# A change to a kernel

A Trainium2 kernel in raw Bass for eight cores. Each change is traced through the code before it is run; then its result is given, and at the end why.

## The inputs

From the reference program:

~~~python
kernel_name = 'mk_sandwich_d1_jaxref_4096_1839da'
def setup_inputs(seed: int = 0):
    np.random.seed(seed)
    _w = jnp.asarray
    def _L0_attn_setup():
        import math
        import jax, jax.numpy as jnp
        import numpy as np
        NUM_HEADS = 32
        HIDDEN = 4096
        HEAD_DIM = HIDDEN // NUM_HEADS
        NEG_INF = -1e+30
        def _alibi_slopes(n: int) -> jnp.ndarray:
            cp2 = 2 ** math.floor(math.log2(n))
            base = 2.0 ** (-2.0 ** (-(math.log2(cp2) - 3)))
            slopes = base ** np.arange(1, cp2 + 1, dtype=np.float64)
            if cp2 != n:
                extra_base = 2.0 ** (-2.0 ** (-(math.log2(2 * cp2) - 3)))
                rem = min(cp2, n - cp2)
                extra = extra_base ** np.arange(1, 1 + 2 * rem, 2, dtype=np.float64)
                slopes = np.concatenate([slopes, extra])
            return jnp.asarray(slopes, dtype=jnp.float32)
        key = jax.random.key(seed)
        k1, k2, k3 = jax.random.split(key, 3)
        B, S = (2, 2048)
        hidden_states = jax.random.normal(k1, (B, S, HIDDEN), dtype=jnp.float32)
        Wqkv = jax.random.normal(k2, (HIDDEN, NUM_HEADS * HEAD_DIM + 2 * HEAD_DIM), dtype=jnp.float32) * 0.02
        Wo = jax.random.normal(k3, (HIDDEN, HIDDEN), dtype=jnp.float32) * 0.02
        return {'hidden_states': hidden_states, 'Wqkv': Wqkv, 'Wo': Wo}
    _L0_attn_in = _L0_attn_setup()
    def _L0_ffn_setup():
        import jax, jax.numpy as jnp
        import numpy as np
        import math
        D = 4096
        TOKENS = (4, 2048)
        P = 0.8
        def conn_dense(kernel, x):
            w = jnp.where(kernel, jnp.asarray(1.0, x.dtype), jnp.asarray(-1.0, x.dtype))
            return x @ w
        def ei_dense(x, kernel, scale, p):
            in_dim = x.shape[-1]
            ne = round(in_dim * p)
            x_exc = x[..., :ne]
            x_inh = x[..., ne:]
            xx = jnp.concatenate([x_exc, -p / (1.0 - p) * x_inh], axis=-1)
            return scale * conn_dense(kernel, xx)
        key = jax.random.key(seed)
        ks = jax.random.split(key, 4)
        x = jax.random.normal(ks[0], (*TOKENS, D), dtype=jnp.float32)
        k0 = jax.random.bernoulli(ks[1], 0.5, (D, D))
        k1 = jax.random.bernoulli(ks[2], 0.5, (D, D))
        k2 = jax.random.bernoulli(ks[3], 0.5, (D, D))
        s = jnp.asarray(1.0 / math.sqrt(D), dtype=jnp.float32)
        return {'x': x, 'k0': k0, 's0': s, 'k1': k1, 's1': s, 'k2': k2, 's2': s}
    _L0_ffn_in = _L0_ffn_setup()
    _d = {
        "L0_attn_hidden_states": _L0_attn_in["hidden_states"],
        "L0_attn_Wqkv": _L0_attn_in["Wqkv"],
        "L0_attn_Wo": _L0_attn_in["Wo"],
        "L0_ffn_k0": _L0_ffn_in["k0"],
        "L0_ffn_s0": _L0_ffn_in["s0"],
        "L0_ffn_k1": _L0_ffn_in["k1"],
        "L0_ffn_s1": _L0_ffn_in["s1"],
        "L0_ffn_k2": _L0_ffn_in["k2"],
        "L0_ffn_s2": _L0_ffn_in["s2"],
    }
    _x0 = _d["L0_attn_hidden_states"]
    _d["L0_attn_hidden_states"] = jax.random.normal(jax.random.fold_in(jax.random.key(seed), 1), (8, 2048, 4096), dtype=_x0.dtype)
    del _x0
    return _d
~~~

## The kernel

This version passes the check below. Parts that the changes do not touch are left out, as marked.

~~~python
import math
import contextlib
import numpy as np
import ml_dtypes
import concourse.bass as bass
import concourse.mybir as mybir
from concourse.bass_utils import run_bass_kernel_spmd
F32 = mybir.dt.float32
BF16 = mybir.dt.bfloat16
U8 = mybir.dt.uint8
AF = mybir.ActivationFunctionType
ALU = mybir.AluOpType
D = 4096
S = 2048
NH = 32
HD = 128
NE = 3277
TB = 512
NB = 4
EPS = 1e-5
SCALE = float(np.float32(HD ** -0.5))
NEG = -1e30
# ... lines 23 to 29 stand in the diff
    return [float(np.float32(base ** (h + 1))) for h in range(NH)]
SLOPES = _slopes()
def _tier(h):
    if h < 4:
        return 64
    if h < 8:
        return 128
    if h < 12:
        return 256
    return 512
def _subtiles(h, qq, kt):
    qs = max(0, kt * 128 - qq * 512)
    T = _tier(h)
    qg0 = qq * 512 + qs
    qg_end = (qq + 1) * 512
    subs = []
    q = qg0
    while q < qg_end:
        q_hi = min(qg_end, (q // T + 1) * T)
        subs.append((q - qg0, q_hi - q, kt * 128 - (q_hi - 1)))
        q = q_hi
    return qs, 512 - qs, subs
def _plan_ebias():
    cols = {}
    for h in range(NH):
        for qq in range(4):
            for kt in range(4 * qq + 4):
                for _, _, delta in _subtiles(h, qq, kt)[2]:
                    cols.setdefault((h, delta), len(cols))
    tab = np.zeros((128, max(1, len(cols))), dtype=np.float32)
    p = np.arange(128, dtype=np.float64)
    for (h, delta), c in cols.items():
        tab[:, c] = (SLOPES[h] * (p + delta)).astype(np.float32)
    return cols, tab
EB_COLS, EB_TAB = _plan_ebias()
ORDER = [("qkv", 0), ("wo", 0),
         ("qkv", 1), ("f1", 0), ("f2", 0), ("f3", 0), ("wo", 1),
         ("qkv", 2), ("f1", 1), ("f2", 1), ("f3", 1), ("wo", 2),
         ("qkv", 3), ("f1", 2), ("f2", 2), ("wo", 3), ("f3", 2),
         ("f1", 3), ("f2", 3), ("f3", 3)]
LN_AT = {("wo", 0): [(0, 1)], ("qkv", 1): [(1, 0)], ("wo", 1): [(0, 2)],
         ("qkv", 2): [(1, 1)], ("wo", 2): [(0, 3)], ("qkv", 3): [(1, 2)],
         ("f3", 2): [(1, 3)]}
LN2_AT = {("wo", 1): 0, ("wo", 2): 1, ("f1", 3): 2}
ATT_AT = {("f1", 0): 1, ("f1", 1): 2, ("f1", 2): 3}
QKV_ORDER = [32, 33] + list(range(32))
NTILES = {"qkv": 34, "wo": 32, "f1": 32, "f2": 32, "f3": 32}
BASE, AFFB, EVAB, EVDB = {}, {}, {}, {}
_n = _a = _ea = _ed = 0
for _st in ORDER:
    BASE[_st], AFFB[_st], EVAB[_st], EVDB[_st] = _n, _a, _ea, _ed
    _n += NTILES[_st[0]]
    _a += 32 if _st[0] in ("f1", "f2", "f3") else 0
    _ea += NTILES[_st[0]] if _st[0] in ("qkv", "wo", "f3") else 0
    _ed += 32 if _st[0] in ("f1", "f2") else 0
NT_ALL = _n
LNI = {(0, 0): 0}
for _st in ORDER:
    for _l in LN_AT.get(_st, []):
        LNI[_l] = len(LNI)
XUSE = [(0, 0, tl) for tl in range(4)]
for _st in ORDER:
    if _st in LN2_AT:
        XUSE += [(2, LN2_AT[_st], tl) for tl in range(4)]
    for _k, _i in LN_AT.get(_st, []):
        XUSE += [(_k, _i, tl) for tl in range(4)]
XUSE += [(2, 3, tl) for tl in range(4)]
XI = {use: n for n, use in enumerate(XUSE)}
N1 = {use: n for n, use in enumerate([x for x in XUSE if x[0] == 1])}
N2 = {use: n for n, use in enumerate([x for x in XUSE if x[0] == 2])}
RQ = {}
for _tl in range(4):
    RQ["x", 0, 0, _tl] = len(RQ)
for _st in ORDER:
    if _st[0] == "qkv" and _st[1] > 0:
        RQ["y", _st[1] - 1] = len(RQ)
    if _st == ("f3", 2):
        RQ["y", 3] = len(RQ)
    if _st in LN2_AT:
        RQ["f", LN2_AT[_st]] = len(RQ)
    for _k, _i in LN_AT.get(_st, []):
        for _tl in range(4):
            RQ["x", _k, _i, _tl] = len(RQ)
RQ["f", 3] = len(RQ)
# ... lines 114 to 129 stand in the diff
    ATT_BASE[_i] = _j
    _j += len(att_steps(_i))
def diag_count(i):
    return sum(NH * 4 for _ in range(i))
def t_slots(stage):
    if stage in LN2_AT:
        return [15 + 5 * tl for tl in range(4)], [13 + 5 * tl for tl in range(4)]
    return [6 + 6 * tl for tl in range(4)], [4 + 6 * tl for tl in range(4)]
def build_program():
    nc = bass.Bass("TRN2", target_bir_lowering=False)
    x_h = nc.dram_tensor("x", [S, D], F32, kind="ExternalInput").ap()
    wq_h = nc.dram_tensor("wq", [34, 128, D], F32, kind="ExternalInput").ap()
    wo_h = nc.dram_tensor("wo", [32, 128, D], F32, kind="ExternalInput").ap()
    k_h = [nc.dram_tensor(f"k{n}", [32, 128, D], U8, kind="ExternalInput").ap()
# ... lines 144 to 150 stand in the diff
    eb_h = nc.dram_tensor("ebias", [128, EB_TAB.shape[1]], F32,
                          kind="ExternalInput").ap()
    x1_h = nc.dram_tensor("x1sp", [S, D], F32, kind="Internal").ap()
    out_h = nc.dram_tensor("out", [S, D], F32, kind="ExternalOutput").ap()
    ctx = contextlib.ExitStack()
    def sbt(name, shape, dt):
        return ctx.enter_context(nc.sbuf_tensor(name, shape, dt))
    Xb = sbt("Xb", [128, 32 * TB], BF16)
    Qb = sbt("Qb", [128, 32 * TB], BF16)
# ... lines 160 to 174 stand in the diff
    sv1 = sbt("sv1", [1, 4], F32)
    svec = sbt("svec", [128, 12], F32)
    cst = sbt("cst", [128, 2], F32)
    bnx = sbt("bnx", [128, 8, 6], F32)
    mvx = sbt("mvx", [128, 2, 2], F32)
    lnx = sbt("lnx", [128, 4], F32)
    rsx = sbt("rsx", [128, 2], F32)
    bny = sbt("bny", [128, 4, 8, 6], F32)
    mvy = sbt("mvy", [128, 4, 2], F32)
    rsy = sbt("rsy", [128, 4], F32)
    c1 = sbt("c1", [128, 4, 4], F32)
    bnf = sbt("bnf", [128, 4, 8, 6], F32)
    mvf = sbt("mvf", [128, 4, 2], F32)
    rsf = sbt("rsf", [128, 4], F32)
    cc = sbt("cc", [128, 4], F32)
    cm = sbt("cm", [128, 4], F32)
# ... lines 191 to 197 stand in the diff
    sIni = sem("sIni")
    sW = [sem(f"sW{n}") for n in range(NS)]
    sAff = sem("sAff")
    sTile = sem("sTile")
    sEvA = sem("sEvA")
    sEvD = sem("sEvD")
    sST = sem("sST")
# ... lines 205 to 210 stand in the diff
    sZN = sem("sZN")
    sTr = sem("sTr")
    sTev = sem("sTev")
    sXL = [sem("sXL0"), sem("sXL1")]
    sX1 = sem("sX1")
    sX1S = [sem("sX1S0"), sem("sX1S1")]
    sO2 = sem("sO2")
    sOUT = [sem("sOUT0"), sem("sOUT1")]
    def fm(buf, c):
        return buf[:, c * TB:(c + 1) * TB]
    def tm(buf, tl, lo, hi):
        return buf[:, tl * D + lo:tl * D + hi]
    def t_dst(buf, r, tl):
        return buf[:, :].rearrange("p (c n) -> p c n", n=TB)[
            :, r * 8:r * 8 + 8, tl * 128:(tl + 1) * 128]
    LN_DST = {0: Xb, 1: Vx}
    def ln_dst(kind, i):
        return Qb if (kind, i) == (1, 3) else LN_DST[kind]
    class Once:
        def __init__(self, e):
            self.e = e
            self.seen = {}
        def wait_ge(self, s, v):
            if v > self.seen.get(id(s), 0):
                self.seen[id(s)] = v
                self.e.wait_ge(s, v)
    with ctx:
# ... lines 238 to 256 stand in the diff
                v.tensor_scalar(svec[:, 4:6], svec[:, 0:2], 2.0, None, ALU.mult)
                v.tensor_scalar(svec[:, 6:7], svec[:, 2:3], 1.0, None, ALU.mult)
                v.tensor_scalar(svec[:, 7:9], svec[:, 0:2], 2.0 * EI, None, ALU.mult)
        with nc.Block() as blk:
            @blk.gpsimd
            def _(gp):
                for stage in ORDER:
                    kind, i = stage
                    for p in range(NTILES[kind]):
                        n = BASE[stage] + p
                        if kind == "qkv":
                            src = wq_h[QKV_ORDER[p]]
                        elif kind == "wo":
                            src = wo_h[p]
                        else:
                            src = k_h[("f1", "f2", "f3").index(kind)][p]
                        if n >= NS:
                            gp.wait_ge(sTile, n - NS + 1)
                        gp.dma_start(out=wst[:, n % NS, :], in_=src
# ... lines 276 to 279 left out
            def _(sy):
                for u, use in enumerate(XUSE):
                    kind, i, tl = use
                    row = i * TB + tl * 128
                    src = x1_h if kind == 2 else x_h
                    for hf in range(2):
# ... lines 286 to 293 left out
                        sy.dma_start(out=xf[:, hf * 2048:(hf + 1) * 2048],
                                     in_=src[row:row + 128,
# ... lines 296 to 308 left out
                                         in_=xf[:, hf * 2048:(hf + 1) * 2048]
                                         ).then_inc(sOUT[hf], 16)
            @blk.tensor
            def _(t):
                tw = Once(t)
                free = {}
                def bank(b):
                    if b in free:
                        tw.wait_ge(*free[b])
                    return pb[b]
                def weight(stage, p):
                    n = BASE[stage] + p
                    if stage[0] in ("f1", "f2", "f3"):
                        tw.wait_ge(sAff, AFFB[stage] + p + 1)
# ... lines 323 to 349 stand in the diff
                    h, kt = steps[j]
                    qs, wd, _ = _subtiles(h, i, kt)
                    g = ATT_BASE[i] + j
                    tw.wait_ge(sEvA, EVAB["qkv", i] + 2 + h + 1)
                    bank(S0 + g % 2)
                    t.matmul(pb[S0 + g % 2][:, 0:wd],
                             KT[:, kt * 128:(kt + 1) * 128],
                             Qb[:, h * TB + qs:(h + 1) * TB],
                             start=True, stop=True).then_inc(sST, 1)
                    free[S0 + g % 2] = (sEXP, g + 1)
                def transposes(kind, i, tl):
                    L = 4 * LNI[kind, i] + tl
                    tw.wait_ge(sZN, L + 1)
                    for r in range(4):
                        b = T0 + r % 2
                        bank(b)
                        for c in range(8):
                            m = t.transpose(pt[b][:, c, :],
                                            zn[:, (r * 8 + c) * 128:
                                               (r * 8 + c + 1) * 128], idt[:])
                        m.then_inc(sTr, 1)
                        free[b] = (sTev, 4 * L + r + 1)
                def beside(stage, p):
                    for kind, i in LN_AT.get(stage, []):
                        for tl, slot in enumerate(t_slots(stage)[0]):
                            if slot == p:
                                transposes(kind, i, tl)
                def feature_major(stage, src, due, ai, off, fo):
                    kind, i = stage
                    for p in range(NTILES[kind]):
                        w = weight(stage, p)
                        b = (BASE[stage] + p) % 2
                        bank(b)
                        if fo == 33 and p == 1:
                            for tl in range(4):
                                for c in range(32):
                                    m = t.matmul(
                                        pb[b][:, tl * 128:(tl + 1) * 128],
                                        src[:, c * TB + tl * 128:
                                            c * TB + tl * 128 + 128],
                                        w[:, c * 128:(c + 1) * 128],
                                        start=(c == 0), stop=(c == 31))
                        else:
                            for c in range(32):
                                if kind == "f2" and p == 0 and c >= 29:
                                    tw.wait_ge(sEvD, EVDB["f1", i] + c + 1)
                                m = t.matmul(pb[b][:, :],
                                             w[:, c * 128:(c + 1) * 128],
# ... lines 398 to 407 stand in the diff
                        else:
                            free[b] = (sEvD, EVDB[stage] + p + 1)
                        beside(stage, p)
                def token_major(stage, src):
                    kind, i = stage
                    for s in range(8):
                        for g in range(4):
                            p = 4 * s + g
# ... lines 416 to 422 stand in the diff
                                b = (4 * s + tl) % 6
                                if g == 0:
                                    bank(b)
                                for ii in range(8):
                                    c = g * 8 + ii
                                    m = t.matmul(
                                        pb[b][:, :],
                                        src[:, c * TB + tl * 128:
                                            c * TB + tl * 128 + 128],
                                        w[:, ii * 512:(ii + 1) * 512],
                                        start=(c == 0), stop=(c == 31))
# ... lines 434 to 461 stand in the diff
                        token_major(stage, Vx)
            @blk.vector
            def _(v):
                vw = Once(v)
                done = {"aff": 0}
                def affine_to(kidx):
                    while done["aff"] < kidx:
                        a = done["aff"]
                        st = [x for x in ORDER if x[0] in ("f1", "f2", "f3")
                              and AFFB[x] <= a < AFFB[x] + 32][0]
                        n = BASE[st] + a - AFFB[st]
                        vw.wait_ge(sW[n % NS], 16 * (n // NS + 1))
                        v.tensor_scalar(wst[:, n % NS, :], wst[:, n % NS, :],
                                        2.0, -1.0, ALU.mult, ALU.add
# ... lines 476 to 486 left out
                def normalise(use):
                    kind, i, tl = use
                    L = 4 * LNI[kind, i] + tl
                    vw.wait_ge(sRs, RQ["x", kind, i, tl] + 1)
                    if L > 0:
                        vw.wait_ge(sTr, 4 * L)
                    v.tensor_scalar(zn[:, :], xf[:, :], mvx[:, L % 2, 0:1],
                                    rsx[:, L % 2:L % 2 + 1],
                                    ALU.subtract, ALU.mult).then_inc(sZN, 1)
                def ln0(i):
                    for tl in range(4):
                        use = (0, i, tl)
                        vw.wait_ge(sXL[0], 16 * (XI[use] + 1))
                        vw.wait_ge(sXL[1], 16 * (XI[use] + 1))
# ... lines 501 to 504 left out
                def ln1(i):
                    vw.wait_ge(sRs, RQ["y", i] + 1)
                    v.scalar_tensor_tensor(c1[:, i, :], mvy[:, :, 0], -1.0,
                                           rsy[:, :], ALU.mult, ALU.mult)
                    for tl in range(4):
                        use = (1, i, tl)
                        for hf in range(2):
                            vw.wait_ge(sXL[hf], 16 * (XI[use] + 1))
                            lo, hi = hf * 2048, (hf + 1) * 2048
                            v.scalar_tensor_tensor(
                                xf[:, lo:hi], tm(Ub, tl, lo, hi),
                                rsy[:, tl:tl + 1], xf[:, lo:hi],
                                ALU.mult, ALU.add).then_inc(sX1, 1)
# ... lines 518 to 523 left out
                def ln2(i):
                    vw.wait_ge(sRs, RQ["f", i] + 1)
                    v.scalar_tensor_tensor(cm[:, :], mvf[:, :, 0], -1.0,
                                           rsf[:, :], ALU.mult, ALU.mult)
# ... lines 528 to 530 left out
                    for tl in range(4):
                        for hf in range(2):
                            vw.wait_ge(sXL[hf], 16 * (XI[2, i, tl] + 1))
                            lo, hi = hf * 2048, (hf + 1) * 2048
                            v.scalar_tensor_tensor(
                                xf[:, lo:hi], tm(Xb, tl, lo, hi),
                                rsf[:, tl:tl + 1], xf[:, lo:hi],
                                ALU.mult, ALU.add)
                            v.drain()
                            v.tensor_scalar(xf[:, lo:hi], xf[:, lo:hi],
                                            cc[:, tl:tl + 1], None, ALU.add
                                            ).then_inc(sO2, 1)
                            yield
                def att_mask(i, j):
                    steps = att_steps(i)
                    if j < len(steps):
                        h, kt = steps[j]
                        g = ATT_BASE[i] + j
                        if kt >= 4 * i:
                            vw.wait_ge(sST, g + 1)
                            v.tensor_tensor(pb[S0 + g % 2][:, 0:128],
                                            pb[S0 + g % 2][:, 0:128],
# ... lines 553 to 566 stand in the diff
                    ps = pb[(BASE[stage] + p) % 2]
                    if p < 26:
                        m = v.tensor_scalar(fm(dst, p), ps[:, :],
                                            svec[:, 4 + layer:5 + layer], 0.0,
                                            ALU.mult, ALU.max)
                        if p == 25:
                            v.drain()
                            m = v.tensor_scalar(fm(dst, p), fm(dst, p), cs[:, 0:1],
                                                None, ALU.mult)
                    else:
                        m = v.tensor_scalar(fm(dst, p), ps[:, :],
                                            svec[:, 7 + layer:8 + layer], 0.0,
                                            ALU.mult, ALU.min)
                    m.then_inc(sEvD, 1)
                def slice_stats(stage, s, src, st):
                    for tl in range(4):
                        vw.wait_ge(sEvA, EVAB[stage] + 4 * s + tl + 1)
                        v.bn_stats(st[:, tl, s, :], tm(src, tl, s * 512, (s + 1) * 512))
                def whole_stats(st, mv):
                    v.drain()
                    for tl in range(4):
                        m = v.bn_aggr(mv[:, tl, :],
                                      st[:, tl, :, :].rearrange("p a b -> p (a b)"))
# ... lines 590 to 609 stand in the diff
                        dst = Ub if kind == "f1" else Vx
                        affine_to(AFFB[stage] + 2)
# ... lines 612 to 627 stand in the diff
                        if stage in LN2_AT:
                            sides.append(ln2(LN2_AT[stage]))
                        for k, li in LN_AT.get(stage, []):
                            sides.append(ln0(li) if k == 0 else ln1(li))
                        if kind == "f3":
                            affine_to(AFFB[stage] + 2)
                        for s in range(8):
                            for g in range(4):
                                if kind == "f3":
                                    affine_to(min(AFFB[stage] + 4 * s + g + 3,
                                                  AFFB[stage] + 32))
                                if g == 1 and s > 0:
                                    slice_stats(stage, s - 1, src, st)
                                p = 4 * s + g
# ... lines 642 to 644 left out
                                for side in sides:
                                    if next(side, 1) is None:
                                        break
                        for side in sides:
                            for _ in side:
                                pass
                        slice_stats(stage, 7, src, st)
                        whole_stats(st, mv)
                for _ in ln2(3):
                    pass
            @blk.scalar
            def _(s):
                sw = Once(s)
                def rstd(key, var, dst):
# ... lines 659 to 662 left out
                    s.activation(dst, lnx[:, 0:n], AF.Exp, scale=cst[:, 1:2]
# ... lines 664 to 668 left out
                def t_evac(kind, i, tl):
                    L = 4 * LNI[kind, i] + tl
                    for r in range(4):
                        sw.wait_ge(sTr, 4 * L + r + 1)
                        s.activation(t_dst(ln_dst(kind, i), r, tl),
                                     pt[T0 + r % 2][:, :, :], AF.Identity
                                     ).then_inc(sTev, 1)
                def beside(stage, p):
                    for kind, i in LN_AT.get(stage, []):
# ... lines 678 to 682 left out
                                rstd_row(kind, i, tl)
                def exps(i, j):
                    h, kt = att_steps(i)[j]
                    qs, wd, subs = _subtiles(h, i, kt)
                    g = ATT_BASE[i] + j
                    sw.wait_ge(sST, g + 1)
                    if kt >= 4 * i:
                        sw.wait_ge(sMSK, diag_count(i) + 4 * h + kt - 4 * i + 1)
                    sw.wait_ge(sPV, g - 3)
                    for off, w, delta in subs:
                        col = EB_COLS[h, delta]
                        m = s.activation(PT[:, g % 4, off:off + w],
                                         pb[S0 + g % 2][:, off:off + w],
                                         AF.Exp, bias=eb[:, col:col + 1], scale=SCALE)
                    m.then_inc(sEXP, 1)
# ... lines 698 to 711 stand in the diff
                            if p == 0:
                                m = s.activation(KT[:, i * TB:(i + 1) * TB],
# ... lines 714 to 720 stand in the diff
                                m = s.activation(fm(Qb, p - 2), ps[:, :], AF.Identity)
                            m.then_inc(sEvA, 1)
                            if p == 0 and i > 0:
                                rstd(("y", i - 1), mvy[:, :, 1], rsy[:, :])
                            beside(stage, p)
                        if i == 0:
                            for j in range(120, 128):
                                exps(0, j)
# ... lines 729 to 742 stand in the diff
                            for g in range(4):
                                p = 4 * sl + g
                                if g == 3:
                                    sw.wait_ge(sTile, BASE[stage] + p + 1)
                                    for tl in range(4):
                                        b = (4 * sl + tl) % 6
                                        if kind == "wo":
                                            m = s.activation(
                                                tm(dst, tl, sl * 512, sl * 512 + 512),
                                                pb[b][:, :], AF.Identity)
                                        else:
                                            m = s.activation(
                                                tm(dst, tl, sl * 512, sl * 512 + 512),
                                                pb[b][:, :], AF.Identity,
                                                scale=svec[:, 6:7])
                                        m.then_inc(sEvA, 1)
                                if p == 0 and stage in LN2_AT:
                                    rstd(("f", LN2_AT[stage]), mvf[:, :, 1], rsf[:, :])
                                if p == 0 and stage == ("f3", 2):
                                    rstd(("y", 3), mvy[:, :, 1], rsy[:, :])
                                beside(stage, p)
                rstd(("f", 3), mvf[:, :, 1], rsf[:, :])
# ... lines 765 to 778 stand in the diff
        w.reshape(32, 128, nf, 128).transpose(2, 1, 0, 3)).reshape(nf, 128, D)
def _by_slices(w):
    return np.ascontiguousarray(
        w.reshape(4, 8, 128, 8, 512).transpose(3, 0, 2, 1, 4)).reshape(32, 128, D)
def kernel(L0_attn_hidden_states, L0_attn_Wqkv, L0_attn_Wo,
           L0_ffn_k0, L0_ffn_s0, L0_ffn_k1, L0_ffn_s1, L0_ffn_k2, L0_ffn_s2):
    x = np.ascontiguousarray(np.asarray(L0_attn_hidden_states, dtype=np.float32))
    wq = _by_features(np.asarray(L0_attn_Wqkv, dtype=np.float32))
    wo = _by_slices(np.asarray(L0_attn_Wo, dtype=np.float32))
    k0 = _by_features(np.asarray(L0_ffn_k0).view(np.uint8))
    k1 = _by_features(np.asarray(L0_ffn_k1).view(np.uint8))
    k2 = _by_slices(np.asarray(L0_ffn_k2).view(np.uint8))
    sv = np.zeros((1, 4), dtype=np.float32)
# ... lines 792 to 801 stand in the diff
    out = np.stack([r["out"] for r in res.results], axis=0)
    return out.astype(np.float32)
~~~

## The check

Each version is built for the chip and then run in the instruction-level simulator with its race detector on. The run must end, and the outputs must be finite and agree with the reference within bounds. A version can fail by a data race, a semaphore race, a deadlock, NaN or inf, wrong values, a read of memory that it has not written, or a refusal by the build. The simulator fills memory that was never written with NaN and refuses most reads of bytes that still belong to an earlier tile.

## Change 1, to the kernel above

~~~diff
--- before.py
+++ after.py
@@ -23,7 +23,8 @@
 EI = -4.0
 NS = 4
 S0, S1 = 2, 3
-PV0, DN0 = 4, 6
+PV0 = 4
+VW = 132
 T0 = 6
 def _slopes():
     base = 2.0 ** (-2.0 ** (-(math.log2(32) - 3)))
@@ -114,16 +115,29 @@
 def att_steps(i):
     return [(h, kt) for h in range(NH) for kt in range(4 * i + 4)]
 def att_due(i):
-    out = {}
+    steps, turn, move = {}, {}, {}
     n = len(att_steps(i))
-    if i == 0:
-        for j in range(n):
-            out.setdefault((4 + j // 4, 2 * (j % 4) + 1), []).append(j)
-        return out
-    for j in range(n):
-        m = j * 506 // n
-        out.setdefault((m // 8, m % 8), []).append(j)
-    return out
+    for j in range(n + 2):
+        if i == 0:
+            at = 8 * (4 + j // 4) + 2 * (j % 4) + 1
+        else:
+            at = j * 500 // (n + 2)
+        steps.setdefault((at // 8, at % 8), []).append(j)
+        h = head_end(i, j - 2)
+        if h is not None:
+            m = at + 2
+            while m % 8 not in (3, 5):
+                m += 1
+            turn.setdefault((m // 8, m % 8), []).append(h)
+            move.setdefault((m // 8, m % 8 + 2), []).append(h)
+    return steps, turn, move
+def head_end(i, j):
+    steps = att_steps(i)
+    if 0 <= j < len(steps) and steps[j][1] == 4 * i + 3:
+        return steps[j][0]
+    return None
+LATE0 = [h for (slot, _), hs in att_due(0)[1].items() if slot > 33 for h in hs]
+NO_ATT = ({}, {}, {})
 ATT_BASE = {}
 _j = 0
 for _i in range(4):
@@ -144,7 +158,6 @@
            for n in range(3)]
     sv_h = nc.dram_tensor("svals", [1, 4], F32, kind="ExternalInput").ap()
     id_h = nc.dram_tensor("ident", [128, 128], BF16, kind="ExternalInput").ap()
-    on_h = nc.dram_tensor("ones128", [128, 128], BF16, kind="ExternalInput").ap()
     onr_h = nc.dram_tensor("onesrow", [1, 128], F32, kind="ExternalInput").ap()
     tri_h = nc.dram_tensor("tri", [128, 128], F32, kind="ExternalInput").ap()
     cs_h = nc.dram_tensor("cs", [128, 1], F32, kind="ExternalInput").ap()
@@ -160,15 +173,15 @@
     Ub = sbt("Ub", [128, 32 * TB], BF16)
     Vx = sbt("Vx", [128, 32 * TB], BF16)
     KT = sbt("KT", [128, S], BF16)
-    Vb = sbt("Vb", [128, 16, 128], BF16)
+    Vb = sbt("Vb", [128, 16, VW], BF16)
     wst = sbt("wst", [128, NS, D], BF16)
     xf = sbt("xf", [128, D], F32)
     zn = sbt("zn", [128, D], BF16)
     PT = sbt("PT", [128, 4, TB], BF16)
-    DR = sbt("DR", [128, TB], F32)
+    At = sbt("At", [128, 2, 4, 128], BF16)
+    rc = sbt("rc", [128, 4], F32)
     eb = sbt("eb_sb", [128, EB_TAB.shape[1]], F32)
     idt = sbt("idt", [128, 128], BF16)
-    on1 = sbt("on1", [128, 128], BF16)
     onr = sbt("onr", [1, 128], F32)
     tri = sbt("tri_sb", [128, 128], F32)
     cs = sbt("cs_sb", [128, 1], F32)
@@ -191,7 +204,7 @@
     pb = [ctx.enter_context(nc.psum_tensor(f"pb{n}", [128, 512], F32))
           for n in range(8)]
     pt = {n: pb[n].ap().bitcast(BF16).rearrange("p (c n) -> p c n", n=128)
-          for n in (T0, T0 + 1)}
+          for n in (0, 1, T0, T0 + 1)}
     def sem(name):
         return ctx.enter_context(nc.semaphore(name))
     sCon = sem("sCon")
@@ -205,6 +218,8 @@
     sMSK = sem("sMSK")
     sEXP = sem("sEXP")
     sPV = sem("sPV")
+    sNM = sem("sNM")
+    sAT = sem("sAT")
     sATe = sem("sATe")
     sMv = sem("sMv")
     sRs = sem("sRs")
@@ -238,19 +253,20 @@
         with nc.Block() as blk:
             @blk.sync
             def _(sy):
-                for dst, src in ((idt[:], id_h), (on1[:], on_h), (onr[:], onr_h),
+                for dst, src in ((idt[:], id_h), (onr[:], onr_h),
                                  (tri[:], tri_h), (cs[:], cs_h), (eb[:], eb_h),
                                  (sv1[:], sv_h)):
                     sy.dma_start(out=dst, in_=src).then_inc(sCon, 16)
             @blk.tensor
             def _(t):
-                t.wait_ge(sCon, 7 * 16)
+                t.wait_ge(sCon, 6 * 16)
                 t.matmul(pb[0][:, 0:4], onr[:, :], sv1[0:1, 0:4],
                          start=True, stop=True).then_inc(sIni, 1)
             @blk.vector
             def _(v):
                 v.memset(cst[:, 0:1], EPS)
                 v.memset(cst[:, 1:2], -0.5)
+                v.memset(Vb[:, :, 128:129], 1.0)
                 v.wait_ge(sIni, 1)
                 v.tensor_scalar(svec[:, 0:4], pb[0][:, 0:4], 1.0, None, ALU.mult)
                 v.drain()
@@ -323,27 +339,33 @@
                     else:
                         tw.wait_ge(sW[n % NS], 16 * (n // NS + 1))
                     return wst[:, n % NS, :]
-                def pv_den(i, j):
+                def pv(i, j):
                     h, kt = att_steps(i)[j]
                     qs, wd, _ = _subtiles(h, i, kt)
                     g = ATT_BASE[i] + j
                     hh = i * NH + h
-                    last = kt == 4 * i + 3
-                    if kt == 0:
-                        bank(DN0 + hh % 2)
-                        bank(PV0 + hh % 2)
                     tw.wait_ge(sEXP, g + 1)
-                    t.matmul(pb[DN0 + hh % 2][:, qs:512], on1[:, :],
-                             PT[:, g % 4, 0:wd], start=(kt == 0), stop=last)
-                    t.matmul(pb[PV0 + hh % 2][:, qs:512], Vb[:, kt, :],
-                             PT[:, g % 4, 0:wd], start=(kt == 0), stop=last
-                             ).then_inc(sPV, 1)
-                    if last:
-                        free[DN0 + hh % 2] = (sATe, 2 * hh + 1)
-                        free[PV0 + hh % 2] = (sATe, 2 * hh + 2)
+                    for q in range(qs // 128, 4):
+                        if kt == 0:
+                            bank(PV0 + q)
+                        m = t.matmul(pb[PV0 + q][:, 0:129],
+                                     PT[:, g % 4, q * 128 - qs:q * 128 - qs + 128],
+                                     Vb[:, kt, 0:129],
+                                     start=(kt == 0), stop=(kt == 4 * i + q))
+                        if kt == 4 * i + q:
+                            free[PV0 + q] = (sNM, 4 * hh + q + 1)
+                    m.then_inc(sPV, 1)
+                def att_transpose(i, h, b):
+                    hh = i * NH + h
+                    tw.wait_ge(sNM, 4 * hh + 4)
+                    bank(b)
+                    for q in range(4):
+                        m = t.transpose(pt[b][:, q, :], At[:, hh % 2, q, :], idt[:])
+                    m.then_inc(sAT, 1)
+                    free[b] = (sATe, hh + 1)
                 def att(i, j):
                     if j >= 2:
-                        pv_den(i, j - 2)
+                        pv(i, j - 2)
                     steps = att_steps(i)
                     if j >= len(steps):
                         return
@@ -398,10 +420,12 @@
                                              fm(src, c),
                                              start=(c == 0), stop=(c == 31))
                                 if c % 4 == 3 and c < 31:
-                                    for j in due.get((off + p, c // 4), []):
+                                    for j in due[0].get((off + p, c // 4), []):
                                         att(ai, j)
+                                    for h in due[1].get((off + p, c // 4), []):
+                                        att_transpose(ai, h, 1 - b)
                         m.then_inc(sTile, 1)
-                        for j in due.get((off + p, 7), []):
+                        for j in due[0].get((off + p, 7), []):
                             att(ai, j)
                         if kind == "qkv":
                             free[b] = (sEvA, EVAB[stage] + p + 1)
@@ -416,7 +440,7 @@
                             w = weight(stage, p)
                             if s == 0:
                                 if kind == "wo":
-                                    tw.wait_ge(sATe, 2 * (i * NH + 8 * (g + 1)))
+                                    tw.wait_ge(sATe, i * NH + 8 * (g + 1))
                                 else:
                                     tw.wait_ge(sEvD, EVDB["f2", i] + 8 * (g + 1))
                             for tl in range(4):
@@ -434,28 +458,28 @@
                                 if g == 3:
                                     free[b] = (sEvA, EVAB[stage] + 4 * s + tl + 1)
                             m.then_inc(sTile, 1)
+                            if stage == ("wo", 0) and p == 0:
+                                for n, h in enumerate(LATE0):
+                                    att_transpose(0, h, T0 + n % 2)
                             beside(stage, p)
                 for tl in range(4):
                     transposes(0, 0, tl)
-                due, ai = {}, None
+                due, ai = NO_ATT, None
                 for stage in ORDER:
                     kind, i = stage
                     if kind == "qkv":
                         tw.wait_ge(sTev, 16 * (LNI[0, i] + 1))
-                        feature_major(stage, Xb, att_due(0) if i == 0 else {}, 0, 0, 33)
+                        feature_major(stage, Xb, att_due(0) if i == 0 else NO_ATT, 0, 0, 33)
                         if i == 0:
                             for j in range(120, 130):
                                 att(0, j)
                     elif kind == "f1":
                         tw.wait_ge(sTev, 16 * (LNI[1, i] + 1))
                         ai = ATT_AT.get(stage)
-                        due = att_due(ai) if ai else {}
+                        due = att_due(ai) if ai else NO_ATT
                         feature_major(stage, ln_dst(1, i), due, ai, 0, 0)
                     elif kind == "f2":
                         feature_major(stage, Ub, due, ai, 32, 0)
-                        if ai:
-                            for j in range(2):
-                                att(ai, len(att_steps(ai)) + j)
                     elif kind == "wo":
                         token_major(stage, Qb)
                     else:
@@ -553,14 +577,22 @@
                                             tri[:], ALU.add).then_inc(sMSK, 1)
                     if j >= 2:
                         h, kt = steps[j - 2]
-                        if kt == 4 * i + 3:
-                            hh = i * NH + h
+                        q = kt - 4 * i
+                        hh = i * NH + h
+                        if q == 0 and hh >= 2:
+                            vw.wait_ge(sAT, hh - 1)
+                        if q >= 0:
                             vw.wait_ge(sPV, ATT_BASE[i] + j - 1)
-                            v.reciprocal(DR[:, :], pb[DN0 + hh % 2][:, :]
-                                         ).then_inc(sATe, 1)
+                            v.reciprocal(rc[:, q:q + 1], pb[PV0 + q][:, 128:129])
                             v.drain()
-                            v.tensor_tensor(fm(Qb, h), pb[PV0 + hh % 2][:, :],
-                                            DR[:, :], ALU.mult).then_inc(sATe, 1)
+                            v.tensor_scalar(At[:, hh % 2, q, :], pb[PV0 + q][:, 0:128],
+                                            rc[:, q:q + 1], None, ALU.mult
+                                            ).then_inc(sNM, 1)
+                def att_move(i, h, b):
+                    vw.wait_ge(sAT, i * NH + h + 1)
+                    v.tensor_scalar(fm(Qb, h).rearrange("p (q n) -> p q n", n=128),
+                                    pt[b][:, 0:4, :], 1.0, None, ALU.mult
+                                    ).then_inc(sATe, 1)
                 def hidden(stage, dst, p):
                     vw.wait_ge(sTile, BASE[stage] + p + 1)
                     layer = ("f1", "f2").index(stage[0])
@@ -590,20 +622,29 @@
                     m.then_inc(sMv, 1)
                 for _ in ln0(0):
                     pass
-                due, ai = {}, None
+                due, ai = NO_ATT, None
                 for stage in ORDER:
                     kind, i = stage
                     if kind == "qkv":
                         if i == 0:
-                            for j in range(130):
+                            due = att_due(0)
+                            for p in range(34):
+                                for e in range(8):
+                                    for j in due[0].get((p, e), []):
+                                        att_mask(0, j)
+                                    for h in due[2].get((p, e), []):
+                                        att_move(0, h, 1 - (BASE[stage] + p) % 2)
+                            for j in range(120, 130):
                                 att_mask(0, j)
+                            for n, h in enumerate(LATE0):
+                                att_move(0, h, T0 + n % 2)
                         else:
                             for _ in ln1(i - 1):
                                 pass
                     elif kind in ("f1", "f2"):
                         if kind == "f1":
                             ai = ATT_AT.get(stage)
-                            due = att_due(ai) if ai else {}
+                            due = att_due(ai) if ai else NO_ATT
                         side = ln2(LN2_AT[stage]) if stage in LN2_AT else iter(())
                         off = 0 if kind == "f1" else 32
                         ahead = 32 if stage == ("f2", 2) else 34
@@ -612,16 +653,15 @@
                         for p in range(32):
                             affine_to(AFFB[stage] + min(p + 3, ahead))
                             for e in range(8):
-                                for j in due.get((off + p, e), []):
+                                for j in due[0].get((off + p, e), []):
                                     att_mask(ai, j)
+                                for h in due[2].get((off + p, e), []):
+                                    att_move(ai, h, 1 - (BASE[stage] + p) % 2)
                             hidden(stage, dst, p)
                             if p >= 2 and p % 3 == 0:
                                 next(side, None)
                         for _ in side:
                             pass
-                        if kind == "f2" and ai:
-                            for j in range(2):
-                                att_mask(ai, len(att_steps(ai)) + j)
                     else:
                         src, st, mv = (Ub, bny, mvy) if kind == "wo" else (Xb, bnf, mvf)
                         sides = []
@@ -698,14 +738,14 @@
                 for tl in range(4):
                     rstd_row(0, 0, tl)
                     t_evac(0, 0, tl)
-                due, ai = {}, None
+                due, ai = NO_ATT, None
                 for stage in ORDER:
                     kind, i = stage
                     if kind == "qkv":
-                        due = att_due(0) if i == 0 else {}
+                        due = att_due(0) if i == 0 else NO_ATT
                         for p in range(34):
                             for e in range(8):
-                                for j in due.get((p, e), []):
+                                for j in due[0].get((p, e), []):
                                     exps(0, j)
                             sw.wait_ge(sTile, BASE[stage] + p + 1)
                             ps = pb[(BASE[stage] + p) % 2]
@@ -714,7 +754,7 @@
                                                  ps[:, :], AF.Identity)
                             elif p == 1:
                                 m = s.activation(
-                                    Vb[:, 4 * i:4 * i + 4, :],
+                                    Vb[:, 4 * i:4 * i + 4, 0:128],
                                     ps[:, :].rearrange("p (a b) -> p a b", b=128),
                                     AF.Identity)
                             else:
@@ -729,14 +769,15 @@
                     elif kind in ("f1", "f2"):
                         if kind == "f1":
                             ai = ATT_AT.get(stage)
-                            due = att_due(ai) if ai else {}
+                            due = att_due(ai) if ai else NO_ATT
                         if stage in LN2_AT:
                             rstd(("f", LN2_AT[stage]), mvf[:, :, 1], rsf[:, :])
                         off = 0 if kind == "f1" else 32
                         for p in range(32):
                             for e in range(8):
-                                for j in due.get((off + p, e), []):
-                                    exps(ai, j)
+                                for j in due[0].get((off + p, e), []):
+                                    if j < len(att_steps(ai)):
+                                        exps(ai, j)
                     else:
                         dst = Ub if kind == "wo" else Xb
                         for sl in range(8):
@@ -765,14 +806,13 @@
     return nc
 def _consts():
     ident = np.eye(128, dtype=ml_dtypes.bfloat16)
-    ones128 = np.ones((128, 128), dtype=ml_dtypes.bfloat16)
     onesrow = np.ones((1, 128), dtype=np.float32)
     pp = np.arange(128)
     tri = np.where(pp[:, None] > pp[None, :], np.float32(NEG),
                    np.float32(0.0)).astype(np.float32)
     cs = np.where(25 * 128 + pp[:, None] < NE, np.float32(1.0),
                   np.float32(EI)).astype(np.float32)
-    return ident, ones128, onesrow, tri, cs
+    return ident, onesrow, tri, cs
 def _by_features(w):
     nf = w.shape[1] // 128
     return np.ascontiguousarray(
@@ -792,10 +832,10 @@
     sv[0, 0] = np.float32(L0_ffn_s0)
     sv[0, 1] = np.float32(L0_ffn_s1)
     sv[0, 2] = np.float32(L0_ffn_s2)
-    ident, ones128, onesrow, tri, cs = _consts()
+    ident, onesrow, tri, cs = _consts()
     nc = build_program()
     base = dict(wq=wq, wo=wo, k0=k0, k1=k1, k2=k2, svals=sv,
-                ident=ident, ones128=ones128, onesrow=onesrow, tri=tri,
+                ident=ident, onesrow=onesrow, tri=tri,
                 cs=cs, ebias=EB_TAB)
     in_maps = [dict(base, x=np.ascontiguousarray(x[c])) for c in range(8)]
     res = run_bass_kernel_spmd(nc, in_maps, core_ids=list(range(8)))
~~~

### Trace

1. Hunks in order.
- Constants: `PV0 = 4` alone, `VW = 132`. The PV accumulators become banks 4..7; `T0 = 6` shares 6 and 7.
- `att_due` returns three maps (steps, turn, move); `head_end`, `LATE0` and `NO_ATT` are new.
- `on_h`, `on1` and `ones128` are removed. `Vb` widens to 132, `DR` goes, `At` and `rc` come. `pt` gains banks 0 and 1.
- New semaphores `sNM` and `sAT`. `sCon` wait is 6*16. A memset fills `Vb[:, :, 128:129]`.
- PE: `pv` has queries on the output partitions with a 129th column for the sum; `att_transpose` is new; `feature_major` issues turns; `sATe` counts heads; late turns sit in `("wo", 0)`.
- Vector: `att_mask` normalises per block, and `att_move` copies to `Qb`.
- Scalar: `due[0]`, and `Vb[..., 0:128]`.
- Host: the ones matrix is dropped.

2. Constants load. The list now holds idt, onr, tri, cs, eb, sv1: six DMAs, so 96 is the total and `t.wait_ge(sCon, 6 * 16)` matches it. Per partition, `Vb` gains 16*4*2 = 128 B, `At` 2048 B and `rc` 16 B; `DR` gives back 2048 B and `on1` 256 B. Space shrinks by 112 B.

3. Is every byte of `Vb[:, kt, 0:129]` written before it is read? Columns 0..127 come from the scalar write at p == 1 of the qkv stage. Column 128 comes from the memset in the first block, beside `cst`, which a later block also uses. Columns 129..131 are never read. The score step waits `EVAB["qkv", i] + 2 + h + 1`, which is past the p == 1 evacuation, and pv follows two steps later.

4. `pv` for i = 0, head 0. At kt = 0, qs = 0, so q = 0..3 all start; q = 0 also stops. At kt = 1, qs = 128 and q = 1..3 read PT columns 0, 128, 256. At kt = 3 only q = 3 runs, at PT column 0. For i = 1, kt = 0..4 give qs = 0, and kt = 7 gives q = 3. Each q has its own bank, so no `start` clears another group's written bits; the Trainium skill's PSUM page says that a first matmul clears the whole bank over its quadrants. The output is 129 fp32 columns, within one bank. `sPV` is attached to the last matmul, and matmuls complete in program order.

5. Normalisation reads bank PV0+q after step j-2: the wait is `ATT_BASE[i] + j - 1`, exactly that step's `sPV` count. From then until the next head PE writes only higher q banks, and the next head's kt = 0 waits `sNM` 4*hh+q+1 through `bank`. The `v.drain()` stands between the reciprocal and its use as a scalar. `At` slot and transpose layout: [token, feature] turns into [feature, token] at block q, which is `Qb` column h*512 + q*128 + token. The layout is right.

6. Banks 0 and 1 for turns. In tile p, the turn uses 1-b. `bank(1 - b)` waits for tile p-1's evacuation; the vector does `hidden(p-1)` before tile p's events, and scalar does likewise in qkv. Then `free[b] = (sATe, hh + 1)` holds tile p+1 off until the move. Turns occur at e = 3 or 5 and moves at e = 5 or 7 of the same p, ahead of `hidden(p)`. No conflict is seen. The LN transposes on 6 and 7 belong to stages that carry no attention but the late turns in `("wo", 0)`, and both go through `free`.

7. Which heads of i = 0 are late? Head h ends at step 4h+3, so the map uses j = 4h+5: j//4 = h+1, j%4 = 1, at = 8*(h+5)+3, m = 8*(h+5)+5. The turn is at (h+5, 5). The qkv stage has p = 0..33, so head 28 turns at p = 33 and `LATE0 = [29, 30, 31]`. Steps with 4 + j//4 <= 33 are j < 120; j = 120..129 run after the tile loop on all three engines.

8. Does the reuse of `At` wait for something that can still happen in that tail? The line is `if q == 0 and hh >= 2: vw.wait_ge(sAT, hh - 1)`. For i = 0, q = kt.
- `att_mask(0, 122)`: j-2 = 120 is head 30, kt 0; it waits `sAT` >= 29. Heads 0..28 have turned, 29 increments. It passes.
- `att_mask(0, 126)`: j-2 = 124 is head 31, kt 0; it waits `sAT` >= 30. That needs head 29's turn.

Head 29's turn is issued only by `if stage == ("wo", 0) and p == 0:` in `token_major`, after PE has finished `for j in range(120, 130): att(0, j)`.

9. Can PE get through that tail while the vector stands in `att_mask(0, 126)`? The mask add for step 126 comes before the wait, so `sMSK` reaches 127. The mask for step 127 (head 31, kt 3) is in the next call and is not issued. Scalar `exps(0, 127)` waits `sMSK` >= 4*31 + 3 + 1 = 128, so `sEXP` stays at 127. PE's `att(0, 128)` runs `pv(0, 126)` with `sEXP` >= 127, which is met. `att(0, 129)` runs `pv(0, 127)`, which waits `sEXP` >= 128.

The cycle closes: PE waits for scalar, scalar for the vector's mask 127, the vector for `sAT` 30, and PE would raise `sAT` only after the tail.

10. Is there another source of `sAT`? Its only increment is in `att_transpose`, called from `feature_major` through `due[1]` and from the `LATE0` loop. In qkv 0 `off + p` stops at 33, so the keys of slot 34 and above are never looked up. `Once` only skips waits already satisfied by an earlier wait on that engine; the earlier one was 29. No schedule avoids the cycle.

11. For i >= 1, `at` is at most 500*(n+1)//(n+2) = 499, so the last turn is at slot 62 and the move stays inside the 64 tiles. No late head exists there.

12. Forecast. Nothing printed suggests a build refusal or an earlier race; the layout, banks and column of ones hold up. The certain fault is the two-slot `At` wait for head 31 in the tail of the first attention block, where head 29's transpose lies beyond PE's own wait. The run should stop with PE, scalar and vector all waiting.

Verdict before the run: it deadlocks (chance of passing: 3 in 100).

### Result

The version deadlocked.

~~~text
DeadlockException: Deadlock detected!
simulate(): machine quiescent with 5 timeline(s) still parked — deadlock:
  Core 0: DVE waits for PE, PE waits for ACT, ACT waits for DVE.
  Core 0: DVE is stuck at I-34211 (EventSemaphore, just before kernel.py:586): sAT (Sem115) is 29 and must be >= 30. PE I-4013 (Matmult, kernel.py:363) would add 1, but comes 40 instructions after I-3973, where PE is stuck; 98 more instructions would add to it.
  Core 0: PE is stuck at I-3973 (EventSemaphore, just before kernel.py:351): sEXP (Sem112) is 127 and must be >= 128. ACT I-39924 (Activation, kernel.py:734) would add 1, but comes 2 instructions after I-39922, where ACT is stuck; 1152 more instructions would add to it.
  Core 0: ACT is stuck at I-39922 (EventSemaphore, just before kernel.py:734): sMSK (Sem111) is 127 and must be >= 128. DVE I-34217 (TensorTensor, kernel.py:575) would add 1, but comes 6 instructions after I-34211, where DVE is stuck; 384 more instructions would add to it.
  Core 0: SP is stuck at I-1398 (EventSemaphore, just before kernel.py:310): sZN (Sem119) is 4 and must be >= 5. DVE I-34249 (TensorScalarPtr, kernel.py:517) would add 1, but comes 38 instructions after I-34211, where DVE is stuck; 27 more instructions would add to it.
  Core 0: PL is stuck at I-156 (EventSemaphore, just before kernel.py:291): sTile (Sem107) is 34 and must be >= 35. PE I-4008 (Matmult, kernel.py:452) would add 1, but comes 35 instructions after I-3973, where PE is stuck; 613 more instructions would add to it.
~~~

## Trying a fix

Steps 8 and 9 found it: DVE's sAT wait for 30 is head 31's claim on the `At` slot of head 29, PE stands before `pv(0, 127)` at sEXP 128, and ACT needs sMSK 128. Three late heads need three slots.

~~~diff
--- before.py
+++ after.py
@@ -179,5 +179,5 @@
     zn = sbt("zn", [128, D], BF16)
     PT = sbt("PT", [128, 4, TB], BF16)
-    At = sbt("At", [128, 2, 4, 128], BF16)
+    At = sbt("At", [128, 3, 4, 128], BF16)
     rc = sbt("rc", [128, 4], F32)
     eb = sbt("eb_sb", [128, EB_TAB.shape[1]], F32)
@@ -361,5 +361,5 @@
                     bank(b)
                     for q in range(4):
-                        m = t.transpose(pt[b][:, q, :], At[:, hh % 2, q, :], idt[:])
+                        m = t.transpose(pt[b][:, q, :], At[:, hh % 3, q, :], idt[:])
                     m.then_inc(sAT, 1)
                     free[b] = (sATe, hh + 1)
@@ -580,11 +580,11 @@
                         q = kt - 4 * i
                         hh = i * NH + h
-                        if q == 0 and hh >= 2:
-                            vw.wait_ge(sAT, hh - 1)
+                        if q == 0 and hh >= 3:
+                            vw.wait_ge(sAT, hh - 2)
                         if q >= 0:
                             vw.wait_ge(sPV, ATT_BASE[i] + j - 1)
                             v.reciprocal(rc[:, q:q + 1], pb[PV0 + q][:, 128:129])
                             v.drain()
-                            v.tensor_scalar(At[:, hh % 2, q, :], pb[PV0 + q][:, 0:128],
+                            v.tensor_scalar(At[:, hh % 3, q, :], pb[PV0 + q][:, 0:128],
                                             rc[:, q:q + 1], None, ALU.mult
                                             ).then_inc(sNM, 1)
~~~

Head 31 now shares a slot with head 28 and waits for `sAT` 29, which the turn in tile 33 supplies before the tail. Heads 29, 30 and 31 stay apart until `("wo", 0)`. `At` grows by 1024 bytes per partition, to roughly 205 KiB in all, under 208 KiB. The late turns on banks 6 and 7 and the later blocks have not yet run, so a hidden race or wrong value remains the main risk. Chance of passing: 85 in 100.

The patched version passed the check.

The run confirms that three `At` slots let all three engines finish the first block's tail, and that the late turns and later blocks then pass. It does not test the four edits singly, and the patched version was not run on a chip. The patch cures the fault and adds no order. It gives up 1024 B per partition, so step 2's saving of 112 B becomes a growth of 912 B. The printed code shows no second place to mend.

## Why change 1 failed

The deciding rule comes from the issue order in the code, and the message bears it out: an engine's wait for a free slot can end only if the engine that frees the slot can reach the freeing work without first needing, directly or through another engine, something that the waiting engine issues only after that wait.

Before the change, DVE wrote each normalised head straight into `Qb` and raised `sATe` itself. It had no `At` slot to win back from PE, so nothing in the tail waited for a deferred turn.

A chip would hang too: the semaphore waits are in the program, and the Trainium skill's hang page names unsatisfiable waits as a usual cause (not run).

The trace in hindsight. The forecast of the trace was right. Step 8 decided it by setting the slot wait against a turn that PE issues only after its tail, and step 9 closed the cycle; the message prints the values of both. Step 7's `LATE0 = [29, 30, 31]`, step 2's 112 B saved and step 11's 499 recount correctly. One slip stands in step 7: it says that j = 120..129 run after the tile loop on all three engines, but the scalar tail is `for j in range(120, 128):`, since steps 128 and 129 have no exponential; the forecast does not rest on it. The first run stopped in the first attention block, so it does not test step 11's claim for the later blocks; the patched version, which keeps that schedule and the late turns in `("wo", 0)`, passed.

To carry over. When work that frees a slot of a small ring of buffers is deferred past a loop, take each reuse wait inside that loop, count which increments the freeing engine can have issued by then, and, where one more is needed, check whether that engine must first pass a wait, directly or through another engine, on work that the stalled engine issues only after its own wait.
